# Causal latent attention, layer norm and routed expert feed-forward layer

A Trainium2 kernel in raw Bass, and a series of changes to it. Each change is traced through the code, then its result is given.

For each pair of heads, the tensor engine scores queries against latent keys in 24 units, and the vector engine reduces each unit to negated row maxima. These are transposed and loaded by DMA as row 64 of `q_max`, so that a matmul with a row of ones in `lat_lo` adds them to the scores. Twelve slots of scores with keys on partitions then go through the scalar engine's exponential into six `probs` buffers; the tensor engine multiplies them by the latents while Pool adds them up for the division. The output projection, residual add and normalisation follow, then routing by indirect DMA, eight-deep expert loading, the expert matmuls and a scatter back to the output rows. Counting semaphores order everything between the engines.

## The inputs

The reference program's inputs, by name, type and shape:

~~~text
L0_attn_x_bld: float32 [8, 1024, 256]
L0_attn_Wq: float32 [256, 16, 64]
L0_attn_Wkv_down: float32 [256, 64]
L0_attn_Wk_up: float32 [64, 16, 64]
L0_attn_Wv_up: float32 [64, 16, 64]
L0_attn_Wout: float32 [16, 64, 256]
L0_ffn_w_router: float32 [256, 32]
L0_ffn_w_gate: float32 [32, 256, 256]
L0_ffn_w_up: float32 [32, 256, 256]
L0_ffn_w_down: float32 [32, 256, 256]
~~~

## The kernel

This version passes the check below. Parts that the changes do not touch are left out, as marked.

~~~python
import math
from contextlib import ExitStack
import numpy as np
import concourse.bass as bass
from concourse import mybir
ALU = mybir.AluOpType
ACT = mybir.ActivationFunctionType
AX = mybir.AxisListType
F32 = mybir.dt.float32
F32R = mybir.dt.float32r
BF16 = mybir.dt.bfloat16
I32 = mybir.dt.int32
P = 128
BANK = 512
EPS = 1e-5
MASKED = -1e30
FAR = 2.0 ** 22
def build_layer(nc, x, Wq, Wkv, Wk_up, Wv_up, Wout, w_router, w_gate, w_up, w_down, out):
    B, L, D = x.shape
    _, H, HD = Wq.shape
    LD = Wkv.shape[1]
    E, _, F = w_gate.shape
    T = B * L
    C = int(math.ceil(1.25 * T / E))
    NT = L // P
    NPAIR = H // 2
    KD = D // P
    KF = F // P
    HPB = BANK // P
    assert HD == 64 and LD == 64 and KD == 2 and KF == 2 and NT == 8 and D == 256 and C <= BANK
    SLOTS = E * C
    W = D + 2
    GATE, TOKEN = D, D + 1
    BLOCKS = [(r, min(P, C - r)) for r in range(0, C, P)]
    NB = len(BLOCKS)
    AHEAD = 8
    assert E % AHEAD == 0
    PAIRS = B * NPAIR
    NSLOT = 12
    SLOT = [(0, j) for j in range(HPB)] + [(1, j) for j in range(NT)]
    first_query = lambda t: P * max(0, SLOT[t][1] - HPB * SLOT[t][0])
    on_diagonal = lambda t: SLOT[t][1] >= HPB * SLOT[t][0]
    UNITS = ([(h, i, 0) for i in range(HPB) for h in range(2)]
             + [(h, i, k) for i in range(HPB, NT) for h in range(2) for k in range(2)])
    NU = len(UNITS)
    UNITS_AT = [range(2 * t, 2 * t + 2) for t in range(NSLOT)]
    assert NU == 2 * NSLOT
    NPROBS = 6
    NHEADS = NPAIR + 1
    NADD = 11
    ADDS_OF = [2, 2, 3, 4, 5, 5, 6, 7, 8, 9, 10, 11]
    slots_x = nc.dram_tensor("slots_x", [SLOTS, W], F32, kind="Internal").ap()
    x_tiles = x.rearrange("b (t p) d -> b p t d", p=P)
    out_tiles = out.rearrange("b (t p) d -> b p t d", p=P)
    out_rows = out.rearrange("b l d -> (b l) d")
    with ExitStack() as ctx:
        def sb(name, shape, dt=F32, stack=ctx):
            return stack.enter_context(nc.sbuf_tensor(name, shape, dt))
        def sem(name):
            return ctx.enter_context(nc.semaphore(name))
        turned_ps = [ctx.enter_context(nc.psum_tensor(f"turned_ps{i}", [P, 2, BANK], F32)) for i in range(2)]
        row_ps = [ctx.enter_context(nc.psum_tensor(f"row_ps{i}", [P, BANK], F32)) for i in range(2)]
        value_ps = ctx.enter_context(nc.psum_tensor("value_ps", [P, BANK], F32))
        misc_ps = ctx.enter_context(nc.psum_tensor("misc_ps", [P, BANK], F32))
        ident = sb("ident", [P, P])
        stat6 = sb("stat6", [P, 16, 6])
        mean_var = sb("mean_var", [P, 16, 2])
        var_eps = sb("var_eps", [P, 16])
        rstd = sb("rstd", [P, 16])
        minus_half = sb("minus_half", [P, 16])
        attn = ExitStack()
        ident_bf = sb("ident_bf", [P, P], BF16, attn)
        future_bf = sb("future_bf", [P, P], BF16, attn)
        past_bf = sb("past_bf", [P, P], BF16, attn)
        before_bf = sb("before_bf", [P, P], BF16, attn)
        ones_bf = sb("ones_bf", [P, P], BF16, attn)
        ones_f = sb("ones_f", [P, LD], F32, attn)
        expert_m = sb("expert_m", [P, E], F32, attn)
        expert_i = sb("expert_i", [P, E], I32, attn)
        x_in = [sb(f"x_in{i}", [P, NT, D], F32, attn) for i in range(2)]
        xT_hi = sb("xT_hi", [P, KD, L], F32R, attn)
        xT_lo = sb("xT_lo", [P, KD, L], F32R, attn)
        lat_hi = [sb(f"lat_hi{i}", [P, L], F32R, attn) for i in range(2)]
        lat_lo = [sb(f"lat_lo{i}", [LD + 1, L], F32R, attn) for i in range(2)]
        lat_keys = [sb(f"lat_keys{i}", [P, NT, LD], F32, attn) for i in range(2)]
        fold_hi = sb("fold_hi", [P, KD, NPAIR * P], F32R, attn)
        fold_lo = sb("fold_lo", [P, KD, NPAIR * P], F32R, attn)
        fold_v = sb("fold_v", [P, NPAIR, D], F32, attn)
        q_hl = [sb(f"q_hl{i}", [P, 2, L], F32R, attn) for i in range(2)]
        q_max = sb("q_max", [LD + 1, 2, 2, BANK], F32R, attn)
        probs = sb("probs", [P, NPROBS, 2, BANK], F32, attn)
        sums = [sb(f"sums{c}", [P, 2, BANK], F32, attn) for c in range(2)]
        unit_max = sb("unit_max", [P, NT, 2], F32, attn)
        neg_max = [sb(f"neg_max{c}", [P, NT], F32, attn) for c in range(2)]
        max_rows = [sb(f"max_rows{c}", [NT, P], F32R, attn) for c in range(2)]
# ... lines 96 to 119 left out
        def carve(cols):
            at[0] += cols
            return room[:, at[0] - cols:at[0]]
# ... lines 123 to 129 left out
        ZR = 2
# ... lines 131 to 141 left out
        tail.close()
        const_ready = sem("const_ready")
        w_loaded = sem("w_loaded")
        zeroed = sem("zeroed")
# ... lines 146 to 153 left out
        lat_hi_done = sem("lat_hi_done")
        lat_full_done = sem("lat_full_done")
        q_hi_done = sem("q_hi_done")
        rows_full = sem("rows_full")
        max_done = sem("max_done")
        max_combined = sem("max_combined")
        q_max_loaded = [sem(f"q_max_loaded{c}") for c in range(2)]
        turned_full = sem("turned_full")
        exp_done = sem("exp_done")
        values_done = sem("values_done")
        value_free = sem("value_free")
        added = sem("added")
        sums_turned = sem("sums_turned")
        inverse_done = sem("inverse_done")
        inverse_rows = sem("inverse_rows")
        normalised = sem("normalised")
        dve_step = sem("dve_step")
        var_ready = sem("var_ready")
        rstd_ready = sem("rstd_ready")
        x1_ready = sem("x1_ready")
        alone_step = sem("alone_step")
        alone_scale = sem("alone_scale")
        alone_ready = sem("alone_ready")
        alone_stored = sem("alone_stored")
        logit_ready = sem("logit_ready")
# ... lines 179 to 194 left out
        FIRST_USES = ([("wqT", c) for c in range(4)] + [("wkT", 0), ("wvT", 0)]
# ... lines 196 to 199 left out
        FIRST = {u: i for i, u in enumerate(FIRST_USES)}
        first_bank = lambda n: turned_ps[n // 2 % 2][:, n % 2, :]
        EARLY, LATE = {}, {}
# ... lines 203 to 232 left out
        LAST = B - 1
        ENDING = ([("sums", PAIRS - 1, 1)] + [("proj", LAST, i) for i in range(NT)]
                  + [("x1T", LAST, hf, kd) for hf in range(2) for kd in range(KD)] + [("logits", LAST), ("pos", LAST)])
        MISC_USES = [("maxT", 0, 0)]
# ... lines 237 to 240 left out
        MISC = {u: i for i, u in enumerate(MISC_USES)}
        assert len(MISC) == len(MISC_USES)
        def wait_full(eng, use):
            if use in FIRST:
                eng.wait_ge(first_full, FIRST[use] + 1)
                return first_bank(FIRST[use])
            eng.wait_ge(misc_full, MISC[use] + 1)
            return misc_ps[:, :]
        def free_of(use):
            return first_free[FIRST[use] % 4] if use in FIRST else misc_free
        def wait_emptied(eng, use):
            if use in FIRST:
                eng.wait_ge(first_free[FIRST[use] % 4], FIRST[use] // 4 + 1)
            else:
                eng.wait_ge(misc_free, MISC[use] + 1)
        def y_use(e, n):
            return (e * NB + n) % 2, (e * NB + n) // 2
        ex_ring = [row_ps[0], row_ps[1], value_ps, misc_ps]
        NCONST = 18
        block = ctx.enter_context(nc.Block())
        @block.sync
        def _(sp):
# ... lines 263 to 269 left out
            for b in range(2):
                sp.dma_start(x_in[b][:, :, :], x_tiles[b]).then_inc(x_loaded[b], 16)
            sp.wait_ge(const_ready, 2)
            zero_view = slots_x.rearrange("(n r p) w -> n p r w", r=ZR, p=P)
            for n in range(zero_view.shape[0]):
                sp.dma_start(zero_view[n], zero_rows).then_inc(zeroed, 16)
            def load_q_max(gp, c):
                cols = slice(c * BANK, (c + 1) * BANK)
                sp.wait_ge(q_hi_done, 2 * gp + c + 1)
                for h in range(2):
                    sp.dma_start(q_max[0:LD, c, h, :].bitcast(F32), q_hl[gp % 2][h * LD:(h + 1) * LD, h, cols].bitcast(F32)
                                 ).then_inc(q_max_loaded[c], 16)
                wait_emptied(sp, ("maxT", gp, c))
                sp.dma_start(q_max[LD:LD + 1, c, :, :].rearrange("p h q -> p (h q)").bitcast(F32),
                             max_rows[c][:, :].bitcast(F32)).then_inc(q_max_loaded[c], 16)
            load_q_max(0, 0)
            for gp in range(PAIRS):
                b, p = divmod(gp, NPAIR)
                if gp:
                    sp.wait_ge(turned_full, NSLOT * gp)
                load_q_max(gp, 1)
                if gp + 1 < PAIRS:
                    sp.wait_ge(turned_full, NSLOT * gp + HPB)
                    load_q_max(gp + 1, 0)
                if b and p == 2:
# ... lines 295 to 306 left out
            def load_expert(e):
                k = e % AHEAD
                for m, w in enumerate((w_gate, w_up, w_down)):
                    sp.dma_start(ex_w[:, k, m], w[e].rearrange("(k p) f -> p k f", p=P)).then_inc(ex_loaded[k], 16)
                for n, (r0, nr) in enumerate(BLOCKS):
                    sp.dma_start(ex_x[0:nr, k, n, :], slots_x[e * C + r0:e * C + r0 + nr, :]).then_inc(ex_loaded[k], 16)
            for e in range(E):
                if e >= AHEAD:
                    sp.wait_ge(ex_sent[e % 4], 16 * NB * ((e - AHEAD) // 4 + 1))
                load_expert(e)
            for k in range(4):
                sp.wait_ge(ex_sent[k], 16 * NB * (E // 4))
        @block.gpsimd
        def _(pool):
            nc.gpsimd.memset(zero_rows[:, :, 0:TOKEN], 0.0).then_inc(const_ready, 1)
            nc.gpsimd.memset(zero_rows[:, :, TOKEN:W].bitcast(I32), int(FAR)).then_inc(const_ready, 1)
            nc.gpsimd.memset(mean_var[:, :, :], 0.0).then_inc(const_ready, 1)
            nc.gpsimd.iota(token_i[:, :], [[P, NT]], base=0, channel_multiplier=1).then_inc(const_ready, 1)
            nc.gpsimd.memset(earlier[:, :, :], 0.0).then_inc(const_ready, 1)
            nc.gpsimd.memset(ident[:, :], 0.0).then_inc(const_ready, 1)
            nc.gpsimd.memset(future_bf[:, :], 0.0).then_inc(const_ready, 1)
            nc.gpsimd.memset(past_bf[:, :], 0.0).then_inc(const_ready, 1)
            nc.gpsimd.memset(before_bf[:, :], 1.0).then_inc(const_ready, 1)
            nc.gpsimd.memset(ones_bf[:, :], 1.0).then_inc(const_ready, 1)
            nc.gpsimd.memset(minus_half[:, :], -0.5).then_inc(const_ready, 1)
            nc.gpsimd.iota(expert_i[:, :], [[1, E]], base=-E, channel_multiplier=0).then_inc(const_ready, 1)
            pool.wait_ge(const_ready, 12)
            nc.gpsimd.affine_select(out=ident[:, :], in_=ident[:, :], pattern=[[-1, P]], compare_op=ALU.not_equal,
                                    fill=1.0, base=0, channel_multiplier=1).then_inc(const_ready, 1)
            nc.gpsimd.affine_select(out=future_bf[:, :], in_=future_bf[:, :], pattern=[[-1, P]], compare_op=ALU.is_ge,
                                    fill=MASKED, base=0, channel_multiplier=1).then_inc(const_ready, 1)
            nc.gpsimd.affine_select(out=past_bf[:, :], in_=past_bf[:, :], pattern=[[1, P]], compare_op=ALU.is_ge,
                                    fill=MASKED, base=0, channel_multiplier=-1).then_inc(const_ready, 1)
            nc.gpsimd.affine_select(out=before_bf[:, :], in_=before_bf[:, :], pattern=[[1, P]], compare_op=ALU.is_gt,
                                    fill=0.0, base=0, channel_multiplier=-1).then_inc(const_ready, 1)
            nc.gpsimd.tensor_copy(expert_m[:, :], expert_i[:, :]).then_inc(const_ready, 1)
            nc.gpsimd.tensor_copy(token_f[:, :], token_i[:, :]).then_inc(const_ready, 1)
            nc.gpsimd.memset(ones_f[:, :], 1.0)
            pool.wait_ge(const_ready, NCONST)
            nc.gpsimd.tensor_copy(ident_bf[:, :], ident[:, :]).then_inc(const_ready, 1)
            pool.wait_ge(w_loaded, 16 * 7)
            nc.gpsimd.tensor_copy(wkv_hi[:, :, :], wkv2[:, :, :]).then_inc(wkv_split, 1)
            pool.wait_ge(wkv_split, 1)
            nc.gpsimd.tensor_tensor(wkv_lo[:, :, :], wkv2[:, :, :], wkv_hi[:, :, :].bitcast(F32), ALU.subtract
                                    ).then_inc(wkv_split, 1)
            pool.wait_ge(zeroed, 16 * (SLOTS // (ZR * P)))
            def add_probs(gp, t):
                c, j = SLOT[t]
                n = gp * NSLOT + t
                now = probs[:, n % NPROBS]
                q0 = first_query(t)
                pool.wait_ge(exp_done, n + 1)
                if c == 0 and j == 0:
                    if gp:
                        pool.wait_ge(misc_full, MISC["sums", gp - 1, 0] + 1)
                    nc.gpsimd.tensor_copy(sums[0][:, :, 0:P], now[:, :, 0:P]).then_inc(added, 1)
                elif j == 1:
                    if c == 1 and gp:
                        pool.wait_ge(misc_full, MISC["sums", gp - 1, 1] + 1)
                    before = probs[:, (n - 1) % NPROBS]
                    nc.gpsimd.tensor_tensor(sums[c][:, :, q0:BANK], before[:, :, q0:BANK], now[:, :, q0:BANK], ALU.add
                                            ).then_inc(added, 1)
                elif j > 1:
                    pool.wait_ge(added, gp * NADD + ADDS_OF[t] - 1)
                    nc.gpsimd.tensor_tensor(sums[c][:, :, q0:BANK], sums[c][:, :, q0:BANK], now[:, :, q0:BANK], ALU.add
                                            ).then_inc(added, 1)
            def divide(gp, c):
                dst = headsT[:, gp % NHEADS, c * BANK:(c + 1) * BANK]
                pool.wait_ge(value_free, 2 * gp + c + 1)
                pool.wait_ge(inverse_rows, 2 * gp + c + 1)
                nc.gpsimd.tensor_tensor(dst, dst, rinv_rows[c][:, :], ALU.mult).then_inc(normalised, 1)
            def roots(b, hf):
                tiles = slice(hf * HPB, (hf + 1) * HPB)
                pool.wait_ge(var_ready, b * 2 + hf + 1)
                nc.gpsimd.tensor_tensor(rstd[:, tiles], var_eps[:, tiles], minus_half[:, tiles], ALU.pow
                                        ).then_inc(rstd_ready, 1)
                pool.wait_ge(rstd_ready, b * 2 + hf + 1)
                nc.gpsimd.tensor_tensor(alone[:, 0, tiles], rstd[:, tiles], rstd[:, tiles], ALU.mult
                                        ).then_inc(alone_step, 1)
                pool.wait_ge(alone_step, b * 6 + hf * 3 + 1)
                nc.gpsimd.tensor_tensor(alone[:, 0, tiles], alone[:, 0, tiles], mean_var[:, tiles, 1], ALU.mult
                                        ).then_inc(alone_step, 1)
                pool.wait_ge(alone_step, b * 6 + hf * 3 + 2)
                nc.gpsimd.tensor_scalar(alone[:, 1, tiles], alone[:, 0, tiles], EPS / 4, None, ALU.add
                                        ).then_inc(alone_step, 1)
                pool.wait_ge(alone_step, b * 6 + hf * 3 + 3)
                nc.gpsimd.tensor_tensor(alone[:, 2, tiles], alone[:, 1, tiles], minus_half[:, tiles], ALU.pow
                                        ).then_inc(alone_scale, 1)
            def send(b, i):
                pool.wait_ge(send_ready, b + 1)
                nc.gpsimd.indirect_dma_start(
                    out=slots_x, out_offset=bass.IndirectOffsetOnAxis(ap=send_idx[:, i:i + 1], axis=0),
                    in_=x1[:, i, :], in_offset=None, bounds_check=SLOTS - 1, oob_is_err=False).then_inc(sent, 16)
            for gp in range(PAIRS):
                b, p = divmod(gp, NPAIR)
# ... lines 402 to 414 left out
            for i in range(NT):
                send(LAST, i)
            pool.wait_ge(sent, 16 * NT * B)
            pool.wait_ge(alone_stored, 16 * B)
            def root(e):
                part = slice(e % 4 * NB, (e % 4 + 1) * NB)
                pool.wait_ge(var_ready, 2 * B + e + 1)
                nc.gpsimd.tensor_tensor(rstd[:, part], var_eps[:, part], minus_half[:, part], ALU.pow
                                        ).then_inc(rstd_ready, 1)
                pool.wait_ge(rstd_ready, 2 * B + e + 1)
                nc.gpsimd.tensor_tensor(shift[:, part], neg_mean[:, part], rstd[:, part], ALU.mult
                                        ).then_inc(shift_ready, 1)
            def send_back(e):
                pool.wait_ge(ex_o_ready, e + 1)
                for n, (r0, nr) in enumerate(BLOCKS):
                    nc.gpsimd.indirect_dma_start(
                        out=out_rows, out_offset=bass.IndirectOffsetOnAxis(
                            ap=ex_x[0:nr, e % AHEAD, n, TOKEN:W].bitcast(I32), axis=0),
                        in_=ex_y[0:nr, e % 4, n, :], in_offset=None, bounds_check=T - 1, oob_is_err=False
                        ).then_inc(ex_sent[e % 4], 16)
# ... lines 435 to 442 left out
        def _(pe):
            def take(use):
                if use in FIRST:
                    n = FIRST[use]
                    if n >= 4:
                        pe.wait_ge(first_free[n % 4], n // 4)
                    return first_bank(n)
                if MISC[use]:
                    pe.wait_ge(misc_free, MISC[use])
                return misc_ps[:, :]
            def full_of(use):
                return first_full if use in FIRST else misc_full
            pe.wait_ge(const_ready, NCONST + 1)
            pe.wait_ge(w_loaded, 16 * 7)
            for c in range(4):
# ... lines 458 to 488 left out
            def product(bank, w_hi, w_lo, hf):
                passes = [(w, x, kd) for w, x in ((w_hi, xT_hi), (w_lo, xT_hi), (w_hi, xT_lo)) for kd in range(KD)]
                for n, (w, x, kd) in enumerate(passes):
                    mm = nc.tensor.matmul(bank, w[:, kd, :], x[:, kd, hf * BANK:(hf + 1) * BANK],
                                          start=(n == 0), stop=(n == len(passes) - 1))
                return mm
            def turn_x(b, c):
                use = ("xT", b, c)
                bank = take(use)
                kd, t0 = c // 2, HPB * (c % 2)
                pe.wait_ge(x_loaded[b % 2], 16 * (b // 2 + 1))
                for k in range(HPB):
                    mm = nc.tensor.transpose(bank[:, k * P:(k + 1) * P], x_in[b % 2][:, t0 + k, kd * P:(kd + 1) * P],
                                             ident[:, :])
                mm.then_inc(full_of(use), 1)
            def make_latents(b, hf):
                use = ("lat", b, hf)
                wait_emptied(pe, ("xT", b, hf))
                wait_emptied(pe, ("xT", b, 2 + hf))
                bank = take(use)
                product(bank, wkv_hi, wkv_lo, hf).then_inc(full_of(use), 1)
            def turn_latents(b):
                use = ("keys", b)
                bank = take(use)
                pe.wait_ge(lat_full_done, 2 * (b + 1))
                for j in range(NT):
                    mm = nc.tensor.transpose(bank[:, j * LD:(j + 1) * LD], lat_full[:, j * P:(j + 1) * P], ident[0:LD, 0:LD])
                mm.then_inc(full_of(use), 1)
            def project_q(gp, hf):
                use = ("q", gp, hf)
                b, p = divmod(gp, NPAIR)
                if p == 0:
                    wait_emptied(pe, ("xT", b, hf))
                    wait_emptied(pe, ("xT", b, 2 + hf))
                bank = take(use)
                w = slice(p * P, (p + 1) * P)
                product(bank, fold_hi[:, :, w], fold_lo[:, :, w], hf).then_inc(full_of(use), 1)
            def row_scores(gp, u):
                h, i, k = UNITS[u]
                n = gp * NU + u
                b = gp // NPAIR
                if u in (0, 2 * HPB):
                    wait_emptied(pe, ("q", gp, u // (2 * HPB)))
                    if gp % NPAIR == 0:
                        wait_emptied(pe, ("lat", b, u // (2 * HPB)))
                if n >= 2:
                    pe.wait_ge(max_done, n - 1)
                k0, k1 = k * BANK, min((i + 1) * P, (k + 1) * BANK)
                dst = row_ps[n % 2]
                last = k1 == (i + 1) * P
                mm = nc.tensor.matmul(dst[:, 0:k1 - k0], q_hl[gp % 2][:, h, i * P:(i + 1) * P], lat_hi[b % 2][:, k0:k1],
                                      start=True, stop=not last)
                if last:
                    mm = nc.tensor.matmul(dst[:, k1 - k0 - P:k1 - k0], ident_bf[:, :], future_bf[:, :], start=False, stop=True)
                mm.then_inc(rows_full, 1)
            def turn_max(gp, c):
                use = ("maxT", gp, c)
                bank = take(use)
                if c == 0:
                    pe.wait_ge(max_done, gp * NU + 2 * HPB)
                else:
                    pe.wait_ge(max_combined, gp + 1)
                nc.tensor.transpose(bank[0:NT, 0:P], neg_max[c][:, :], ident[:, :]).then_inc(misc_full, 1)
            def turned_scores(gp, t):
                n = gp * NSLOT + t
                c, j = SLOT[t]
                b = gp // NPAIR
                if n >= 2:
                    pe.wait_ge(exp_done, n - 1)
                q0 = first_query(t)
                keys = slice(j * P, (j + 1) * P)
                cols = slice(c * BANK + q0, (c + 1) * BANK)
                for h in range(2):
                    dst = turned_ps[n % 2][:, h, q0:BANK]
                    nc.tensor.matmul(dst, lat_hi[b % 2][:, keys], q_hl[gp % 2][:, h, cols], start=True, stop=False)
                    if on_diagonal(t):
                        nc.tensor.matmul(turned_ps[n % 2][:, h, q0:q0 + P], ident_bf[:, :], past_bf[:, :],
                                         start=False, stop=False)
                    if h == 0 and j == 0:
                        pe.wait_ge(q_max_loaded[c], 48 * (gp + 1))
                    mm = nc.tensor.matmul(dst, lat_lo[b % 2][:, keys], q_max[:, c, h, q0:BANK], start=False, stop=True)
                mm.then_inc(turned_full, 1)
            def values(n0):
                for n in (n0, n0 + 1):
                    gp, t = divmod(n, NSLOT)
                    c, j = SLOT[t]
                    b = gp // NPAIR
                    if j == 0:
                        if 2 * gp + c:
                            pe.wait_ge(value_free, 2 * gp + c)
                        if gp % NPAIR == 0 and c == 0:
                            wait_emptied(pe, ("keys", b))
                    if n == n0:
                        pe.wait_ge(exp_done, n0 + 2)
                    q0 = first_query(t)
                    for h in range(2):
                        mm = nc.tensor.matmul(value_ps[h * LD:(h + 1) * LD, q0:BANK], lat_keys[b % 2][:, j, :],
                                              probs[:, n % NPROBS, h, q0:BANK], start=(j == 0),
                                              stop=(j == HPB * (c + 1) - 1))
                mm.then_inc(values_done, 1)
            def total(gp, c):
                bank = take(("sums", gp, c))
                pe.wait_ge(added, gp * NADD + (HPB if c == 0 else NADD))
                for h in range(2):
                    mm = nc.tensor.matmul(bank[h * LD:(h + 1) * LD, :], ones_f[:, :], sums[c][:, h, :], start=True, stop=True)
                mm.then_inc(misc_full, 1)
            def project_out(b, i):
                bank = take(("proj", b, i))
                if i % HPB == 0:
                    pe.wait_ge(normalised, 2 * (NPAIR * (b + 1) - 1) + i // HPB + 1)
                for j in range(NPAIR):
                    mm = nc.tensor.matmul(bank[:, 0:D], headsT[:, (NPAIR * b + j) % NHEADS, i * P:(i + 1) * P], fold_v[:, j, :],
                                          start=(j == 0), stop=(j == NPAIR - 1))
                mm.then_inc(misc_full, 1)
            def turn_x1(b, hf, kd):
                bank = take(("x1T", b, hf, kd))
                pe.wait_ge(x1_ready, b * 2 + hf + 1)
                for k in range(HPB):
                    mm = nc.tensor.transpose(bank[:, k * P:(k + 1) * P], x1[:, hf * HPB + k, kd * P:(kd + 1) * P], ident[:, :])
                mm.then_inc(misc_full, 1)
            def route(b):
                bank = take(("logits", b))
                for i in range(NT):
                    for kd in range(KD):
                        mm = nc.tensor.matmul(bank[:, i * E:(i + 1) * E], x1T[:, kd, i * P:(i + 1) * P],
                                              wr[:, kd, :], start=(kd == 0), stop=(kd == KD - 1))
                mm.then_inc(misc_full, 1)
            def count(b):
                bank = take(("pos", b))
                pe.wait_ge(onehot_ready, b + 1)
                nc.tensor.matmul(bank[:, 0:NT * E], before_bf[:, :], onehot[:, :, :].rearrange("p t e -> p (t e)"),
                                 start=True, stop=False)
                for d in range(1, NT):
                    nc.tensor.matmul(bank[:, d * E:NT * E], ones_bf[:, :],
                                     onehot[:, 0:NT - d, :].rearrange("p t e -> p (t e)"), start=False, stop=False)
                nc.tensor.matmul(bank[:, 0:NT * E], ones_bf[:, :], earlier[:, :, :].rearrange("p t e -> p (t e)"),
                                 start=False, stop=True).then_inc(misc_full, 1)
            STAGES = {"xT": turn_x, "lat": make_latents, "keys": turn_latents, "q": project_q, "maxT": turn_max,
                      "sums": total, "proj": project_out, "x1T": turn_x1, "logits": route, "pos": count}
# ... lines 628 to 660 left out
            def transpose_rows(e):
                k = e % AHEAD
                pe.wait_ge(ex_loaded[k], (e // AHEAD + 1) * (16 * (3 + NB)))
                if e:
                    pe.wait_ge(ex_t_ready, e)
                for kd in range(KD):
                    for n, (r0, nr) in enumerate(BLOCKS):
                        mm = nc.tensor.transpose(ex_ring[kd][:, r0:r0 + nr], ex_x[0:nr, k, n, kd * P:(kd + 1) * P],
                                                 ident[0:nr, 0:nr])
                mm.then_inc(ex_t_full, 1)
# ... lines 671 to 702 left out
        def _(act):
            for name, dst in (("wkT", wkT), ("wvT", wvT)):
                use = (name, 0)
                bank = wait_full(act, use)
                nc.scalar.copy(dst, bank).then_inc(free_of(use), 1)
            for h in range(2):
                for kd in range(KD):
# ... lines 710 to 720 left out
            def high_x(b, c):
                bank = wait_full(act, ("xT", b, c))
                nc.scalar.copy(xT_hi[:, c // 2, (c % 2) * BANK:(c % 2 + 1) * BANK], bank).then_inc(xT_hi_done, 1)
            def high_latents(b, hf):
                cols = slice(hf * BANK, (hf + 1) * BANK)
                bank = wait_full(act, ("lat", b, hf))
                nc.scalar.copy(lat_hi[b % 2][:, cols], bank).then_inc(lat_hi_done, 1)
                nc.scalar.copy(lat_full[:, cols], bank[0:LD, :]).then_inc(lat_full_done, 1)
            def high_q(gp, hf):
                cols = slice(hf * BANK, (hf + 1) * BANK)
                bank = wait_full(act, ("q", gp, hf))
                nc.scalar.copy(q_hl[gp % 2][0:LD, 0, cols], bank[0:LD, :])
                nc.scalar.copy(q_hl[gp % 2][LD:, 1, cols], bank[LD:, :]).then_inc(q_hi_done, 1)
            def copy_x1T(b, hf, kd):
                use = ("x1T", b, hf, kd)
                bank = wait_full(act, use)
                nc.scalar.copy(x1T[:, kd, hf * BANK:(hf + 1) * BANK], bank).then_inc(free_of(use), 1)
            STAGES = {"xT": high_x, "lat": high_latents, "q": high_q, "x1T": copy_x1T}
            def exponentials(gp, t):
                n = gp * NSLOT + t
                q0 = first_query(t)
                act.wait_ge(turned_full, n + 1)
                if n >= NPROBS:
                    before = n - NPROBS
                    act.wait_ge(values_done, before // 2 + 1)
                    act.wait_ge(added, before // NSLOT * NADD + ADDS_OF[before % NSLOT])
                nc.scalar.activation(probs[:, n % NPROBS, :, q0:BANK], turned_ps[n % 2][:, :, q0:BANK], ACT.Exp
                                     ).then_inc(exp_done, 1)
            def copy_heads(gp, c):
                if gp >= NHEADS and gp % NPAIR == 1 and c == 0:
                    act.wait_ge(misc_full, MISC["proj", gp // NPAIR - 1, NT - 1] + 1)
                last = gp * NSLOT + (HPB - 1 if c == 0 else NSLOT - 1)
                act.wait_ge(values_done, last // 2 + 1)
                nc.scalar.copy(headsT[:, gp % NHEADS, c * BANK:(c + 1) * BANK], value_ps[:, :]).then_inc(value_free, 1)
            def pass_alone(b, i):
                act.wait_ge(x1_ready, b * 2 + i // HPB + 1)
                act.wait_ge(alone_scale, b * 2 + i // HPB + 1)
                ins = nc.scalar.activation(x_in[b % 2][:, i, :], x1[:, i, 0:D], ACT.Identity, scale=alone[:, 2, i:i + 1])
                if i == NT - 1:
                    ins.then_inc(alone_ready, 1)
            def gate_exponentials(b):
                act.wait_ge(logit_ready, b + 1)
                nc.scalar.activation(work_b[:, :, :], work_a[:, :, :], ACT.Exp).then_inc(gate_exp, 1)
# ... lines 764 to 793 left out
            def activate(e):
                for f in range(KF):
                    act.wait_ge(ex_g_full, e * KF + f + 1)
                    nc.scalar.activation(ex_s[:, e % 4, f, :], turned_ps[f][:, 0, 0:C], ACT.Silu).then_inc(ex_s_ready, 1)
            def normalise_out(e):
                act.wait_ge(shift_ready, e + 1)
                for n, (r0, nr) in enumerate(BLOCKS):
                    k = e % 4 * NB + n
                    last = nc.scalar.activation(ex_y[0:nr, e % 4, n, :], ex_y[0:nr, e % 4, n, :], ACT.Identity,
                                                bias=shift[0:nr, k:k + 1], scale=rstd[0:nr, k:k + 1])
                last.then_inc(ex_o_ready, 1)
            for e in range(0, E, 2):
                for u in range(2):
                    activate(e + u)
                if e:
                    for u in range(2):
                        normalise_out(e + u - 2)
            for u in range(2):
                normalise_out(E - 2 + u)
        @block.vector
        def _(dve):
            steps = [0]
            def step(ins):
                steps[0] += 1
                ins.then_inc(dve_step, 1)
            def settle():
                dve.wait_ge(dve_step, steps[0])
            for i in range(2):
                nc.vector.memset(lat_lo[i][LD:LD + 1, :].bitcast(F32), 1.0)
            for c in range(4):
                use = ("wqT", c)
                bank = wait_full(dve, use)
                nc.vector.tensor_copy(wqT[:, c * BANK:(c + 1) * BANK], bank).then_inc(free_of(use), 1)
            for h in range(2):
                for kd in range(KD):
                    use = ("A", h, kd)
                    part = lambda w: w[:, kd, :].rearrange("p (j h c) -> p j h c", h=2, c=LD)[:, :, h, :]
                    dve.wait_ge(fold_hi_done, h * KD + kd + 1)
                    bank = wait_full(dve, use)
                    nc.vector.scalar_tensor_tensor(part(fold_lo), bank.rearrange("p (j c) -> p j c", c=LD),
                                                   float(HD) ** -0.5, part(fold_hi).bitcast(F32),
                                                   ALU.mult, ALU.subtract).then_inc(free_of(use), 1)
            def low_x(b, c):
                use = ("xT", b, c)
                dve.wait_ge(xT_hi_done, 4 * b + (0, 2, 1, 3).index(c) + 1)
                bank = wait_full(dve, use)
                cols = slice((c % 2) * BANK, (c % 2 + 1) * BANK)
                nc.vector.tensor_tensor(xT_lo[:, c // 2, cols], bank, xT_hi[:, c // 2, cols].bitcast(F32),
                                        ALU.subtract).then_inc(free_of(use), 1)
            def low_latents(b, hf):
                use = ("lat", b, hf)
                dve.wait_ge(lat_hi_done, 2 * b + hf + 1)
                dve.wait_ge(lat_full_done, 2 * b + hf + 1)
                bank = wait_full(dve, use)
                cols = slice(hf * BANK, (hf + 1) * BANK)
                nc.vector.tensor_tensor(lat_lo[b % 2][0:LD, cols], bank[0:LD, :], lat_hi[b % 2][0:LD, cols].bitcast(F32),
                                        ALU.subtract).then_inc(free_of(use), 1)
            def copy_keys(b):
                use = ("keys", b)
                bank = wait_full(dve, use)
                nc.vector.tensor_copy(lat_keys[b % 2][:, :, :].rearrange("p j c -> p (j c)"), bank).then_inc(free_of(use), 1)
            def low_q(gp, hf):
                use = ("q", gp, hf)
                dve.wait_ge(q_hi_done, 2 * gp + hf + 1)
                bank = wait_full(dve, use)
                cols = slice(hf * BANK, (hf + 1) * BANK)
                q = q_hl[gp % 2]
                nc.vector.tensor_tensor(q[LD:, 0, cols], bank[0:LD, :], q[0:LD, 0, cols].bitcast(F32), ALU.subtract)
                nc.vector.tensor_tensor(q[0:LD, 1, cols], bank[LD:, :], q[LD:, 1, cols].bitcast(F32), ALU.subtract
                                        ).then_inc(free_of(use), 1)
            def row_max(gp, u):
                h, i, k = UNITS[u]
                n = gp * NU + u
                c = i // HPB
                width = min((i + 1) * P, (k + 1) * BANK) - k * BANK
                at = h * HPB + i % HPB
                if u in (0, 2 * HPB) and gp:
                    dve.wait_ge(misc_full, MISC["maxT", gp - 1, c] + 1)
                dst = neg_max[0][:, at:at + 1] if c == 0 else unit_max[:, at, k:k + 1]
                dve.wait_ge(rows_full, n + 1)
                ins = nc.vector.tensor_reduce(dst, row_ps[n % 2][:, 0:width], AX.X, ALU.max, negate=True)
                ins.then_inc(max_done, 1)
                if u == NU - 1:
                    dve.wait_ge(max_done, n + 1)
                    nc.vector.tensor_reduce(neg_max[1][:, :], unit_max[:, :, :], AX.X, ALU.min).then_inc(max_combined, 1)
            def copy_max(gp, c):
                use = ("maxT", gp, c)
                if gp:
                    dve.wait_ge(q_max_loaded[c], 48 * gp)
                bank = wait_full(dve, use)
                nc.vector.tensor_copy(max_rows[c][:, :], bank[0:NT, 0:P]).then_inc(misc_free, 1)
            def invert(gp, c):
                use = ("sums", gp, c)
                n = 2 * gp + c
                bank = wait_full(dve, use)
# ... lines 889 to 897 left out
            def statistics(b, i):
                wait_emptied(dve, ("proj", b, i))
                step(nc.vector.bn_stats(stat6[:, i, :], x1[:, i, 0:D]))
            def add_x(b, i):
                use = ("proj", b, i)
                if b and i == 0:
                    dve.wait_ge(sent, 16 * NT * b)
                dve.wait_ge(x_loaded[b % 2], 16 * (b // 2 + 1))
                bank = wait_full(dve, use)
                nc.vector.tensor_tensor(x1[:, i, 0:D], bank[:, 0:D], x_in[b % 2][:, i, :], ALU.add).then_inc(misc_free, 1)
                if i % HPB:
                    statistics(b, i - 1)
                if i % HPB == HPB - 1:
                    statistics(b, i)
            def variance(b, hf):
                tiles = slice(hf * HPB, (hf + 1) * HPB)
                settle()
                for i in range(hf * HPB, (hf + 1) * HPB):
                    last = nc.vector.bn_aggr(mean_var[:, i, :], stat6[:, i, :])
                step(last)
                settle()
                nc.vector.tensor_scalar(var_eps[:, tiles], mean_var[:, tiles, 1], EPS, None, ALU.add).then_inc(var_ready, 1)
            def normalise(b, hf):
                dve.wait_ge(rstd_ready, b * 2 + hf + 1)
                for i in range(hf * HPB, (hf + 1) * HPB):
                    last = nc.vector.tensor_scalar(x1[:, i, 0:D], x1[:, i, 0:D], mean_var[:, i, 0:1], rstd[:, i:i + 1],
                                                   ALU.subtract, ALU.mult)
                last.then_inc(x1_ready, 1)
            over = lambda k: rt[:, k, :].unsqueeze(2).to_broadcast([P, NT, E])
            each = expert_m[:, :].unsqueeze(1).to_broadcast([P, NT, E])
# ... lines 928 to 942 left out
            def place(b):
# ... lines 944 to 965 left out
                settle()
                nc.vector.tensor_scalar(token_f[:, :], token_f[:, :], float(L), None, ALU.add).then_inc(routed, 1)
                nc.vector.tensor_copy(send_idx[:, :], rt[:, 8, :]).then_inc(send_ready, 1)
            STAGES = {"xT": low_x, "lat": low_latents, "keys": copy_keys, "q": low_q, "maxT": copy_max, "sums": invert,
# ... lines 970 to 1002 left out
            def copy_rows(e):
                dve.wait_ge(ex_t_full, e + 1)
                nc.vector.tensor_copy(ex_xT[:, e % 4, 0, :], ex_ring[0][:, 0:C])
                nc.vector.tensor_copy(ex_xT[:, e % 4, 1, :], ex_ring[1][:, 0:C]).then_inc(ex_t_ready, 1)
            def hidden(e):
                for f in range(KF):
                    dve.wait_ge(ex_s_ready, e * KF + f + 1)
                    nc.vector.tensor_tensor(ex_h[:, e % 4, f, :], ex_s[:, e % 4, f, :], turned_ps[f][:, 1, 0:C],
                                            ALU.mult).then_inc(ex_h_ready[f], 1)
            def add_to_rows(e):
# ... lines 1013 to 1015 left out
                for n, (r0, nr) in enumerate(BLOCKS):
# ... lines 1017 to 1019 left out
                    last = nc.vector.scalar_tensor_tensor(ex_y[0:nr, e % 4, n, :], ex_ring[2 + bank][0:nr, 0:D],
                                                          row[:, GATE:TOKEN], row[:, 0:D], ALU.mult, ALU.add)
                    last.then_inc(ex_y_free[bank], 1)
                for n, (r0, nr) in enumerate(BLOCKS):
                    bank, uses = y_use(e, n)
# ... lines 1025 to 1044 left out
_INS = ["L0_attn_x_bld", "L0_attn_Wq", "L0_attn_Wkv_down", "L0_attn_Wk_up", "L0_attn_Wv_up", "L0_attn_Wout",
        "L0_ffn_w_router", "L0_ffn_w_gate", "L0_ffn_w_up", "L0_ffn_w_down"]
_OUT = "layer_out"
def kernel(**inputs):
# ... lines 1049 to 1052 left out
    for name in _INS:
        a = np.ascontiguousarray(inputs[name])
        arrays["in_" + name] = a
        aps.append(nc.dram_tensor("in_" + name, a.shape, mybir.dt.from_np(a.dtype), kind="ExternalInput").ap())
    aps.append(nc.dram_tensor(_OUT, inputs["L0_attn_x_bld"].shape, F32, kind="ExternalOutput").ap())
# ... lines 1058 to 1061 left out
~~~

## The check

Each version is built for the chip and then run in the instruction-level simulator with its race detector on. The run must end, and the outputs must be finite and agree with the reference within bounds. A version can fail by a data race (a PSUM bank conflict among them), a semaphore race, a deadlock, NaN or inf, wrong values, a read of memory that it has not written, or a refusal by the build. The simulator fills memory that was never written with NaN and refuses most reads of bytes that still belong to an earlier tile.

## Change 1, to the kernel above

~~~diff
--- before.py
+++ after.py
@@ -818,8 +818,6 @@
                 ins.then_inc(dve_step, 1)
             def settle():
                 dve.wait_ge(dve_step, steps[0])
-            for i in range(2):
-                nc.vector.memset(lat_lo[i][LD:LD + 1, :].bitcast(F32), 1.0)
             for c in range(4):
                 use = ("wqT", c)
                 bank = wait_full(dve, use)
~~~

The change removes the vector engine's two start-up memsets that write 1.0 into partition `LD` of each `lat_lo` buffer. Two things are to be checked: whether the `dve_step` counts that `settle` waits for still match the increments issued, and whether row `LD` of `lat_lo` is written with 1.0 before `turned_scores` multiplies it by the maxima in `q_max`.

`steps[0] += 1` and `ins.then_inc(dve_step, 1)` stand together inside `step`, and the removed memsets went through neither. The count that `settle` waits for and the increments issued both stay as they were, so this place holds.

Each `lat_lo[i]` is declared `[LD + 1, L]`, 65 partitions. `low_latents` writes `lat_lo[b % 2][0:LD, cols]`, rows 0 to 63, and the removed memset was what filled row 64. That row is the partner of `q_max[LD:LD + 1, ...]`, into which `load_q_max` puts the negated maxima; 1.0 times that row subtracts the maximum from every score.

The reader is the last matmul in `turned_scores`, with `lat_lo[b % 2][:, keys]` as stationary operand. The slice takes all 65 rows. In the first slot, b is 0 and `keys` is 0:128, so 128 elements of row 64 of `lat_lo[0]` are read without ever being written. The wait on `q_max_loaded` at 48 counts only the DMAs into `q_max`, none of which writes `lat_lo`. The check refuses this read of unwritten memory.

Verdict: it reads memory that it has not written, or goes out of bounds.

Result: the version read memory that it had not written, or went out of bounds.

~~~text
RuntimeError: Attempt to read data for sbuf tensor lat_lo0 (id: 26) accessed memory that's partially uninitialized
~~~

## Change 2, to the kernel above

~~~diff
--- before.py
+++ after.py
@@ -41,7 +41,7 @@
     first_query = lambda t: P * max(0, SLOT[t][1] - HPB * SLOT[t][0])
     on_diagonal = lambda t: SLOT[t][1] >= HPB * SLOT[t][0]
     UNITS = ([(h, i, 0) for i in range(HPB) for h in range(2)]
-             + [(h, i, k) for i in range(HPB, NT) for h in range(2) for k in range(2)])
+             + [(h, i, k) for i in range(HPB, NT) for k in range(2) for h in range(2)])
     NU = len(UNITS)
     UNITS_AT = [range(2 * t, 2 * t + 2) for t in range(NSLOT)]
     assert NU == 2 * NSLOT
@@ -70,7 +70,8 @@
         minus_half = sb("minus_half", [P, 16])
         attn = ExitStack()
         ident_bf = sb("ident_bf", [P, P], BF16, attn)
-        future_bf = sb("future_bf", [P, P], BF16, attn)
+        future = sb("future", [P, BANK], F32, attn)
+        masked_row = [sb(f"masked_row{i}", [P, BANK], BF16, attn) for i in range(2)]
         past_bf = sb("past_bf", [P, P], BF16, attn)
         before_bf = sb("before_bf", [P, P], BF16, attn)
         ones_bf = sb("ones_bf", [P, P], BF16, attn)
@@ -163,7 +164,7 @@
         values_done = sem("values_done")
         value_free = sem("value_free")
         added = sem("added")
-        sums_turned = sem("sums_turned")
+        kept = sem("kept")
         inverse_done = sem("inverse_done")
         inverse_rows = sem("inverse_rows")
         normalised = sem("normalised")
@@ -324,7 +325,7 @@
             nc.gpsimd.iota(token_i[:, :], [[P, NT]], base=0, channel_multiplier=1).then_inc(const_ready, 1)
             nc.gpsimd.memset(earlier[:, :, :], 0.0).then_inc(const_ready, 1)
             nc.gpsimd.memset(ident[:, :], 0.0).then_inc(const_ready, 1)
-            nc.gpsimd.memset(future_bf[:, :], 0.0).then_inc(const_ready, 1)
+            nc.gpsimd.memset(future[:, :], 0.0).then_inc(const_ready, 1)
             nc.gpsimd.memset(past_bf[:, :], 0.0).then_inc(const_ready, 1)
             nc.gpsimd.memset(before_bf[:, :], 1.0).then_inc(const_ready, 1)
             nc.gpsimd.memset(ones_bf[:, :], 1.0).then_inc(const_ready, 1)
@@ -333,8 +334,9 @@
             pool.wait_ge(const_ready, 12)
             nc.gpsimd.affine_select(out=ident[:, :], in_=ident[:, :], pattern=[[-1, P]], compare_op=ALU.not_equal,
                                     fill=1.0, base=0, channel_multiplier=1).then_inc(const_ready, 1)
-            nc.gpsimd.affine_select(out=future_bf[:, :], in_=future_bf[:, :], pattern=[[-1, P]], compare_op=ALU.is_ge,
-                                    fill=MASKED, base=0, channel_multiplier=1).then_inc(const_ready, 1)
+            nc.gpsimd.affine_select(out=future[:, BANK - P:], in_=future[:, BANK - P:], pattern=[[-1, P]],
+                                    compare_op=ALU.is_ge, fill=MASKED, base=0, channel_multiplier=1
+                                    ).then_inc(const_ready, 1)
             nc.gpsimd.affine_select(out=past_bf[:, :], in_=past_bf[:, :], pattern=[[1, P]], compare_op=ALU.is_ge,
                                     fill=MASKED, base=0, channel_multiplier=-1).then_inc(const_ready, 1)
             nc.gpsimd.affine_select(out=before_bf[:, :], in_=before_bf[:, :], pattern=[[1, P]], compare_op=ALU.is_gt,
@@ -535,12 +537,9 @@
                     pe.wait_ge(max_done, n - 1)
                 k0, k1 = k * BANK, min((i + 1) * P, (k + 1) * BANK)
                 dst = row_ps[n % 2]
-                last = k1 == (i + 1) * P
-                mm = nc.tensor.matmul(dst[:, 0:k1 - k0], q_hl[gp % 2][:, h, i * P:(i + 1) * P], lat_hi[b % 2][:, k0:k1],
-                                      start=True, stop=not last)
-                if last:
-                    mm = nc.tensor.matmul(dst[:, k1 - k0 - P:k1 - k0], ident_bf[:, :], future_bf[:, :], start=False, stop=True)
-                mm.then_inc(rows_full, 1)
+                rows = slice(h * LD, (h + 1) * LD)
+                nc.tensor.matmul(dst[:, 0:k1 - k0], q_hl[gp % 2][rows, h, i * P:(i + 1) * P], lat_hi[b % 2][rows, k0:k1],
+                                 start=True, stop=True).then_inc(rows_full, 1)
             def turn_max(gp, c):
                 use = ("maxT", gp, c)
                 bank = take(use)
@@ -871,8 +870,13 @@
                     dve.wait_ge(misc_full, MISC["maxT", gp - 1, c] + 1)
                 dst = neg_max[0][:, at:at + 1] if c == 0 else unit_max[:, at, k:k + 1]
                 dve.wait_ge(rows_full, n + 1)
-                ins = nc.vector.tensor_reduce(dst, row_ps[n % 2][:, 0:width], AX.X, ALU.max, negate=True)
-                ins.then_inc(max_done, 1)
+                if k * BANK + width == (i + 1) * P:
+                    nc.vector.tensor_tensor_reduce(masked_row[n % 2][:, 0:width], row_ps[n % 2][:, 0:width], future[:, BANK - width:],
+                                                   scale=-1.0, scalar=-MASKED, op0=ALU.add, op1=ALU.min, accum_out=dst
+                                                   ).then_inc(max_done, 1)
+                else:
+                    nc.vector.tensor_reduce(dst, row_ps[n % 2][:, 0:width], AX.X, ALU.max, negate=True
+                                            ).then_inc(max_done, 1)
                 if u == NU - 1:
                     dve.wait_ge(max_done, n + 1)
                     nc.vector.tensor_reduce(neg_max[1][:, :], unit_max[:, :, :], AX.X, ALU.min).then_inc(max_combined, 1)
~~~

The row-maximum scores now use one 64-row half per head, with units reordered, and the causal mask moves from a matmul to `tensor_tensor_reduce` with `future`. Two things are to be checked: whether `rows` selects, in `q_hl` and `lat_hi`, that head's high part, and whether the reduction's scale, start value and `future` slice leave the negated maximum over visible keys in `dst`.

`high_q` puts head 0's high part in `q_hl[0:LD, 0]` and head 1's in `q_hl[LD:, 1]`; `low_q` fills the opposite halves. `rows` is 0:64 for h = 0 and 64:128 for h = 1, the high part each time. `turned_scores` multiplies all 128 rows of `lat_hi` by both parts, with the halves swapped between heads, so both halves hold the same latents. Dropping the low part only shifts the maximum, and a shift cancels against `sums`. In the new order h equals `n % 2`, so each row half keeps its own `row_ps` bank.

A unit ending at `(i + 1) * P` takes the masked path. `future[:, BANK - width:]` lays its last 128 columns, zero where p - f >= 0 and `MASKED` elsewhere, on the diagonal block. The sum times -1.0, reduced by min from 1e30, is the negated visible maximum. The 16 `unit_max` entries are each written once.

Writes of `masked_row[n % 2]` are ordered: unit n follows `row_scores`, which waited for `max_done` at n - 1, so unit n - 2 is complete. `const_ready` still reaches 12, then 18.

Verdict: it passes the check.

Result: the version passed the check.

## Change 3, on top of change 2

This one passes the check and is taken as given; a later change starts from it.

~~~diff
--- before.py
+++ after.py
@@ -45,6 +45,7 @@
     NU = len(UNITS)
     UNITS_AT = [range(2 * t, 2 * t + 2) for t in range(NSLOT)]
     assert NU == 2 * NSLOT
+    kept_by = lambda n: n // NSLOT * NT + sum(on_diagonal(t) for t in range(n % NSLOT + 1))
     NPROBS = 6
     NHEADS = NPAIR + 1
     NADD = 11
@@ -72,7 +73,6 @@
         ident_bf = sb("ident_bf", [P, P], BF16, attn)
         future = sb("future", [P, BANK], F32, attn)
         masked_row = [sb(f"masked_row{i}", [P, BANK], BF16, attn) for i in range(2)]
-        past_bf = sb("past_bf", [P, P], BF16, attn)
         before_bf = sb("before_bf", [P, P], BF16, attn)
         ones_bf = sb("ones_bf", [P, P], BF16, attn)
         ones_f = sb("ones_f", [P, LD], F32, attn)
@@ -326,7 +326,7 @@
             nc.gpsimd.memset(earlier[:, :, :], 0.0).then_inc(const_ready, 1)
             nc.gpsimd.memset(ident[:, :], 0.0).then_inc(const_ready, 1)
             nc.gpsimd.memset(future[:, :], 0.0).then_inc(const_ready, 1)
-            nc.gpsimd.memset(past_bf[:, :], 0.0).then_inc(const_ready, 1)
+            nc.gpsimd.memset(ones_f[:, :], 1.0).then_inc(const_ready, 1)
             nc.gpsimd.memset(before_bf[:, :], 1.0).then_inc(const_ready, 1)
             nc.gpsimd.memset(ones_bf[:, :], 1.0).then_inc(const_ready, 1)
             nc.gpsimd.memset(minus_half[:, :], -0.5).then_inc(const_ready, 1)
@@ -337,13 +337,11 @@
             nc.gpsimd.affine_select(out=future[:, BANK - P:], in_=future[:, BANK - P:], pattern=[[-1, P]],
                                     compare_op=ALU.is_ge, fill=MASKED, base=0, channel_multiplier=1
                                     ).then_inc(const_ready, 1)
-            nc.gpsimd.affine_select(out=past_bf[:, :], in_=past_bf[:, :], pattern=[[1, P]], compare_op=ALU.is_ge,
-                                    fill=MASKED, base=0, channel_multiplier=-1).then_inc(const_ready, 1)
             nc.gpsimd.affine_select(out=before_bf[:, :], in_=before_bf[:, :], pattern=[[1, P]], compare_op=ALU.is_gt,
                                     fill=0.0, base=0, channel_multiplier=-1).then_inc(const_ready, 1)
             nc.gpsimd.tensor_copy(expert_m[:, :], expert_i[:, :]).then_inc(const_ready, 1)
             nc.gpsimd.tensor_copy(token_f[:, :], token_i[:, :]).then_inc(const_ready, 1)
-            nc.gpsimd.memset(ones_f[:, :], 1.0)
+            pool.sem_inc(const_ready, 1)
             pool.wait_ge(const_ready, NCONST)
             nc.gpsimd.tensor_copy(ident_bf[:, :], ident[:, :]).then_inc(const_ready, 1)
             pool.wait_ge(w_loaded, 16 * 7)
@@ -358,6 +356,11 @@
                 now = probs[:, n % NPROBS]
                 q0 = first_query(t)
                 pool.wait_ge(exp_done, n + 1)
+                if on_diagonal(t):
+                    nc.gpsimd.affine_select(out=now[:, :, q0:q0 + P], in_=now[:, :, q0:q0 + P], pattern=[[0, 2], [1, P]],
+                                            compare_op=ALU.is_ge, fill=0.0, base=0, channel_multiplier=-1
+                                            ).then_inc(kept, 1)
+                    pool.wait_ge(kept, kept_by(n))
                 if c == 0 and j == 0:
                     if gp:
                         pool.wait_ge(misc_full, MISC["sums", gp - 1, 0] + 1)
@@ -537,8 +540,7 @@
                     pe.wait_ge(max_done, n - 1)
                 k0, k1 = k * BANK, min((i + 1) * P, (k + 1) * BANK)
                 dst = row_ps[n % 2]
-                rows = slice(h * LD, (h + 1) * LD)
-                nc.tensor.matmul(dst[:, 0:k1 - k0], q_hl[gp % 2][rows, h, i * P:(i + 1) * P], lat_hi[b % 2][rows, k0:k1],
+                nc.tensor.matmul(dst[:, 0:k1 - k0], q_hl[gp % 2][:, h, i * P:(i + 1) * P], lat_hi[b % 2][:, k0:k1],
                                  start=True, stop=True).then_inc(rows_full, 1)
             def turn_max(gp, c):
                 use = ("maxT", gp, c)
@@ -560,9 +562,6 @@
                 for h in range(2):
                     dst = turned_ps[n % 2][:, h, q0:BANK]
                     nc.tensor.matmul(dst, lat_hi[b % 2][:, keys], q_hl[gp % 2][:, h, cols], start=True, stop=False)
-                    if on_diagonal(t):
-                        nc.tensor.matmul(turned_ps[n % 2][:, h, q0:q0 + P], ident_bf[:, :], past_bf[:, :],
-                                         start=False, stop=False)
                     if h == 0 and j == 0:
                         pe.wait_ge(q_max_loaded[c], 48 * (gp + 1))
                     mm = nc.tensor.matmul(dst, lat_lo[b % 2][:, keys], q_max[:, c, h, q0:BANK], start=False, stop=True)
@@ -579,6 +578,8 @@
                             wait_emptied(pe, ("keys", b))
                     if n == n0:
                         pe.wait_ge(exp_done, n0 + 2)
+                    if on_diagonal(t):
+                        pe.wait_ge(kept, kept_by(n))
                     q0 = first_query(t)
                     for h in range(2):
                         mm = nc.tensor.matmul(value_ps[h * LD:(h + 1) * LD, q0:BANK], lat_keys[b % 2][:, j, :],
~~~

## Change 4, on top of change 3

~~~diff
--- before.py
+++ after.py
@@ -72,7 +72,7 @@
         attn = ExitStack()
         ident_bf = sb("ident_bf", [P, P], BF16, attn)
         future = sb("future", [P, BANK], F32, attn)
-        masked_row = [sb(f"masked_row{i}", [P, BANK], BF16, attn) for i in range(2)]
+        masked_row = sb("masked_row", [P, BANK], F32, attn)
         before_bf = sb("before_bf", [P, P], BF16, attn)
         ones_bf = sb("ones_bf", [P, P], BF16, attn)
         ones_f = sb("ones_f", [P, LD], F32, attn)
@@ -872,7 +872,7 @@
                 dst = neg_max[0][:, at:at + 1] if c == 0 else unit_max[:, at, k:k + 1]
                 dve.wait_ge(rows_full, n + 1)
                 if k * BANK + width == (i + 1) * P:
-                    nc.vector.tensor_tensor_reduce(masked_row[n % 2][:, 0:width], row_ps[n % 2][:, 0:width], future[:, BANK - width:],
+                    nc.vector.tensor_tensor_reduce(masked_row[:, 0:width], row_ps[n % 2][:, 0:width], future[:, BANK - width:],
                                                    scale=-1.0, scalar=-MASKED, op0=ALU.add, op1=ALU.min, accum_out=dst
                                                    ).then_inc(max_done, 1)
                 else:
~~~

The two alternating BF16 `masked_row` buffers become one F32 buffer, which every masked `tensor_tensor_reduce` in `row_max` writes. Two things are to be checked: whether consecutive writes of `masked_row` are ordered as the check requires, given the waits on `rows_full` and `max_done`, and whether the value in `accum_out` remains right with the F32 output.

Units 0 and 1 are (0, 0, 0) and (1, 0, 0). Both end on the diagonal with width 128, so both now write `masked_row[:, 0:128]`. The first waits for `rows_full` at 1, the second for 2. `row_scores` skips its `max_done` wait while n < 2, so unit 1's scores can be full while unit 0's reduction is still running. `row_max` itself waits on `max_done` only at `u == NU - 1`.

For later units `row_scores` waits for `max_done` at n - 1, which covers unit n - 2 and not n - 1. Two buffers matched that distance; one does not. The Trainium skill's page "VectorE: DVE Perf Modes" says that the drain between vector instructions is no data-visibility fence, so queue position does not show that the first write is complete. The second write of `masked_row` is unsynchronised with the first: a data race under the check.

`accum_out` is a separate F32 column, `neg_max[0]` column 0 and then 4, computed in fp32 whatever the elementwise output's type. Since `masked_row` serves only as an output, a chip's results would not be harmed; the rule alone is broken.

Verdict: it fails with a data race.

Result: the version failed with a data race.

~~~text
RaceCondition: Single-core race (core 0)
WRITE(masked_row) without proper synchronization with prior op WRITE(masked_row) which is DVE instruction #24, but this WRITE is only synchronized with DVE instructions through #18.
Prior Instruction I-24036 : DVE TENSOR_TENSOR_REDUCE_ADD_MIN wait:S[rows_full]>=1 out=[dt.float32@masked_row_set:[[512, 128], [1, 128]], dt.float32@neg_max0_set:[[8, 128], [1, 1]]] in=[dt.float32@row_ps0_set:[[512, 128], [1, 128]], dt.float32@future_set+384:[[512, 128], [1, 128]], 1000000000000000000000000000000, -1] isa_opcode=174 verify=True op_name=TENSOR_TENSOR_REDUCE_ADD_MIN rd1_en=True subdim=0 shape=CustomDveShape.TTSS imm2=0.0 row=1 perf_max=0 stateful=False 
[cut]
~~~

## Change 5, on top of change 2

~~~diff
--- before.py
+++ after.py
@@ -45,6 +45,7 @@
     NU = len(UNITS)
     UNITS_AT = [range(2 * t, 2 * t + 2) for t in range(NSLOT)]
     assert NU == 2 * NSLOT
+    kept_by = lambda n: n // NSLOT * NT + sum(on_diagonal(t) for t in range(n % NSLOT + 1))
     NPROBS = 6
     NHEADS = NPAIR + 1
     NADD = 11
@@ -870,13 +871,8 @@
                     dve.wait_ge(misc_full, MISC["maxT", gp - 1, c] + 1)
                 dst = neg_max[0][:, at:at + 1] if c == 0 else unit_max[:, at, k:k + 1]
                 dve.wait_ge(rows_full, n + 1)
-                if k * BANK + width == (i + 1) * P:
-                    nc.vector.tensor_tensor_reduce(masked_row[n % 2][:, 0:width], row_ps[n % 2][:, 0:width], future[:, BANK - width:],
-                                                   scale=-1.0, scalar=-MASKED, op0=ALU.add, op1=ALU.min, accum_out=dst
-                                                   ).then_inc(max_done, 1)
-                else:
-                    nc.vector.tensor_reduce(dst, row_ps[n % 2][:, 0:width], AX.X, ALU.max, negate=True
-                                            ).then_inc(max_done, 1)
+                ins = nc.vector.tensor_reduce(dst, row_ps[n % 2][:, 0:width], AX.X, ALU.max, negate=True)
+                ins.then_inc(max_done, 1)
                 if u == NU - 1:
                     dve.wait_ge(max_done, n + 1)
                     nc.vector.tensor_reduce(neg_max[1][:, :], unit_max[:, :, :], AX.X, ALU.min).then_inc(max_combined, 1)
~~~

The masked `tensor_tensor_reduce` in `row_max` is replaced by a plain negated maximum over the whole unit, so diagonal units include future keys, and an unused `kept_by` is defined. Two things are to be checked: whether `turned_scores` still excludes future keys through `past_bf`, and whether the maximum stays close enough to each row's visible scores that the exponentials and their `sums` do not underflow.

`turned_scores` in the version it starts from still adds `past_bf` through `ident_bf` on each diagonal slot. `past_bf` keeps 0 where f - p >= 0, query at or after key, and holds `MASKED` = -1e30 elsewhere. A future key's score reaches the exponential near -1e30 and becomes 0, so `probs`, `values` and `sums` contain visible keys only.

The new maximum covers at most 127 future keys, those in the query's own block of 128. It is never below the visible maximum at the precision of `row_scores`, so no exponential overflows. The same value goes through `q_max` to every key of a query, and the division by `sums` cancels it. An fp32 exponential stays normal down to about -87. The scores carry `float(HD) ** -0.5` = 1/8, which brings a 64-term product of unit-variance entries to unit spread; losing a row needs an unscaled gap near 700.

Each unit still issues one reduction with one `max_done` increment into the same `dst`, so the counts in `row_scores` and `turn_max` are unchanged. `future` and `masked_row` feed nothing, and `kept_by` emits no instruction.

Verdict: it passes the check.

Result: the version passed the check.

## Change 6, on top of change 2

~~~diff
--- before.py
+++ after.py
@@ -71,7 +71,7 @@
         attn = ExitStack()
         ident_bf = sb("ident_bf", [P, P], BF16, attn)
         future = sb("future", [P, BANK], F32, attn)
-        masked_row = [sb(f"masked_row{i}", [P, BANK], BF16, attn) for i in range(2)]
+        masked_row = sb("masked_row", [P, BANK], F32, attn)
         past_bf = sb("past_bf", [P, P], BF16, attn)
         before_bf = sb("before_bf", [P, P], BF16, attn)
         ones_bf = sb("ones_bf", [P, P], BF16, attn)
@@ -871,7 +871,7 @@
                 dst = neg_max[0][:, at:at + 1] if c == 0 else unit_max[:, at, k:k + 1]
                 dve.wait_ge(rows_full, n + 1)
                 if k * BANK + width == (i + 1) * P:
-                    nc.vector.tensor_tensor_reduce(masked_row[n % 2][:, 0:width], row_ps[n % 2][:, 0:width], future[:, BANK - width:],
+                    nc.vector.tensor_tensor_reduce(masked_row[:, 0:width], row_ps[n % 2][:, 0:width], future[:, BANK - width:],
                                                    scale=-1.0, scalar=-MASKED, op0=ALU.add, op1=ALU.min, accum_out=dst
                                                    ).then_inc(max_done, 1)
                 else:
~~~

The pair of BF16 `masked_row` buffers, chosen by `n % 2`, is replaced by a single F32 buffer for the elementwise output of `tensor_tensor_reduce`. Two things are to be checked: whether the F32 buffer fits the memory that the pair occupied and leaves `accum_out` right, and whether each write of `masked_row` is ordered after the previous unit's write without the alternation.

The pair held 2 × 512 BF16 elements, 2048 bytes per partition; one buffer of 512 F32 elements is also 2048 bytes. `accum_out=dst` is a separate F32 column of `neg_max[0]` or `unit_max`, and the vector engine computes in fp32, so the type of the elementwise output does not enter it. This place holds.

What orders the writes of unit n is `dve.wait_ge(rows_full, n + 1)`. Behind it, `row_scores` for unit n waited for `max_done` at n - 1, meaning units 0 to n - 2 are complete. Unit n - 1 is not in that count, and for n < 2 there is no such wait at all. The alternation by `n % 2` needed only distance two.

Units 0 and 1 are row block 0 of heads 0 and 1, both diagonal and 128 wide, and both write `masked_row[:, 0:128]`. Between their reductions the vector engine waits only for `rows_full` at 2, which says nothing about unit 0's write. The second write races with the first. As `masked_row` is only written, a chip's results would not suffer; the check's rule is broken.

Verdict: it fails with a data race.

Result: the version failed with a data race.

~~~text
RaceCondition: Single-core race (core 0)
WRITE(masked_row) without proper synchronization with prior op WRITE(masked_row) which is DVE instruction #24, but this WRITE is only synchronized with DVE instructions through #18.
Prior Instruction I-23527 : DVE TENSOR_TENSOR_REDUCE_ADD_MIN wait:S[rows_full]>=1 out=[dt.float32@masked_row_set:[[512, 128], [1, 128]], dt.float32@neg_max0_set:[[8, 128], [1, 1]]] in=[dt.float32@row_ps0_set:[[512, 128], [1, 128]], dt.float32@future_set+384:[[512, 128], [1, 128]], 1000000000000000000000000000000, -1] isa_opcode=174 verify=True op_name=TENSOR_TENSOR_REDUCE_ADD_MIN rd1_en=True subdim=0 shape=CustomDveShape.TTSS imm2=0.0 row=1 perf_max=0 stateful=False 
[cut]
~~~
